# A change to a kernel

A Trainium2 kernel in raw Bass. Each change is traced through the code before it is run; then its result is given, and at the end why.

## The inputs

From the reference program:

~~~python
kernel_name = 'mk_vit_tower_postln_d2_tok_img1024_r4_68bce4'
~~~

The reference program's inputs, by name, type and shape:

~~~text
x: float32 [16, 3, 96, 96]
L0_tok_W: float32 [768, 256]
L0_tok_b: float32 [256]
L0_attn_Wq: float32 [256, 256]
L0_attn_Wk: float32 [256, 256]
L0_attn_Wv: float32 [256, 256]
L0_attn_Wo: float32 [256, 256]
L0_attn_bo: float32 [256]
L0_attn_rel_emb: float32 [32, 16]
L0_ffn_gate_w: bfloat16 [32, 256]
L0_ffn_bias: float32 [32]
L0_ffn_W1: bfloat16 [32, 256, 128]
L0_ffn_W3: bfloat16 [32, 256, 128]
L0_ffn_W2: bfloat16 [32, 128, 256]
L0_ffn_sw1: bfloat16 [128, 256]
L0_ffn_sw3: bfloat16 [128, 256]
L0_ffn_sw2: bfloat16 [256, 128]
L1_attn_w_qkv: float32 [768, 256]
L1_attn_w_out: float32 [256, 256]
L1_attn_b_out: float32 [256]
L1_ffn_phi_w: float32 [2048, 256]
L1_ffn_phi_b: float32 [2048]
L1_ffn_expert_w: float32 [64, 256, 256]
L1_ffn_expert_b: float32 [64, 256]
~~~

## The kernel

This version passes the check below. Parts that the changes do not touch are left out, as marked.

~~~python
from contextlib import ExitStack
import concourse.bass as bass
from concourse import mybir
ALU = mybir.AluOpType
ACT = mybir.ActivationFunctionType
AX = mybir.AxisListType
F32 = mybir.dt.float32
F16 = mybir.dt.float16
BF16 = mybir.dt.bfloat16
U32 = mybir.dt.uint32
P = 128
NIMG, SEQ = 16, 36
TOK = NIMG * SEQ
D = 256
KD = D // P
TILES = -(-TOK // P)
TPAD = TILES * P
LAST = TOK - (TILES - 1) * P
HEADS, DH = 16, 16
HH = HEADS // KD
GROUP = NIMG // 2
GT = GROUP * SEQ
SLOT = 64
# ... lines 24 to 27 left out
SE, SP = 64, 32
NP_ = SE * SP
NPT = NP_ // P
HALF = NP_ // 2
EPS = 1e-5
# ... lines 33 to 48 left out
CF_W = _at
# ... lines 50 to 53 left out
CB_W = _at + _at % 2
class Chain:
# ... lines 56 to 63 left out
    def link(self, ins):
        self.need(self.mark(ins))
def build(nc, a, out):
    ctx = ExitStack()
    with ctx:
# ... lines 69 to 72 left out
        bank = [ctx.enter_context(nc.psum_tensor(f"bank{i}", [P, 512], F32)) for i in range(8)]
        cf = sb("cf", [P, CF_W])
        cb = sb("cb", [P, CB_W], BF16)
# ... lines 76 to 87 left out
        hT = sb("hT", [P, KD, TPAD])
        xhi = sb("xhi", [P, KD, TPAD], F16)
        xlo = sb("xlo", [P, KD, TPAD], F16)
        stats = sb("stats", [P, 8, 6])
        mv = sb("mv", [P, 8, 2])
        ln = sb("ln", [P, 5, 8])
# ... lines 94 to 100 left out
        def carve(at, *shape):
            n = 1
            for s in shape:
                n *= s
            v = r1[:, at:at + n]
            assert at + n <= R1, (at, shape)
            if len(shape) > 1:
                names = "abcdef"[:len(shape)]
                v = v.rearrange("p (" + " ".join(names) + ") -> p " + " ".join(names),
                                **{x: s for x, s in zip(names[1:], shape[1:])})
            return v
        patches = carve(0, PATCH_K, TOK)
        tokw = carve(PATCH_K * TOK, PATCH_K, D)
        BD = carve(0, 4, GROUP, HH, SEQ)
        at = 4 * GROUP * HH * SEQ
        Vbd = carve(at, NIMG, HEADS // 2, 32); at += NIMG * HEADS // 2 * 32
        xTi = carve(at, KD, NIMG, SLOT); at += KD * NIMG * SLOT
        pads = carve(at, 2, KD, NIMG, SLOT); at += 2 * KD * NIMG * SLOT
# ... lines 119 to 126 left out
        at = low
        Qs = carve(at, 2, 4, GT); at += 8 * GT
        rt = carve(at, 2, 2, GT)
        E1 = carve(at, 3, 2, 2, 4, SEQ); at += 12 * 4 * SEQ
        dn1 = xhi[:, 0, 0:8 * SEQ].bitcast(F32).rearrange("p (a b) -> p a b", a=2)
        at = 0
# ... lines 133 to 147 left out
        at = 0
        L = carve(at, TILES, NP_); at += TILES * NP_
        phib = carve(at, NP_); at += NP_
        ebr = carve(at, 2, D); at += 2 * D
        Eb = carve(at, 4, HALF)
        CT = carve(at, 2, NPT, P); at += 2 * NPT * P
# ... lines 154 to 160 stand in the diff
        AGAIN = EW_SLOTS + AW_SLOTS + PHI_SLOTS
        def expert_at(e, n=1):
# ... lines 163 to 171 left out
        def s(name):
            if name not in S:
                S[name] = sem(name)
            return S[name]
# ... lines 176 to 183 left out
        for n in ("hT_mm hT_sb h_tr h_res xTi_ok zero_ok bias_mm bias_ok relp_ok "
                  "q_mm q_sb k_mm kbd_ok kbd_act v_mm v_sb_a v_sb_d sc_mm sc_free mx_ok sub_ok exp_ok rs_ok p_ok "
# ... lines 186 to 193 stand in the diff
        def tiles(t):
            return P if t < TILES - 1 else LAST
        def rows(b, t):
            return bank[b + t // 2][:, (t % 2) * D:(t % 2 + 1) * D]
        def piece(g, dh):
            return dh * 2 + g
        @block.sync
        def _(sp):
# ... lines 202 to 204 left out
            sp.dma_start(cf[:, :], a["cf"]).then_inc(s("ld_const"), 16)
            sp.dma_start(cb[:, :], a["cb"]).then_inc(s("ld_const"), 16)
# ... lines 207 to 217 left out
            for k in range(KD):
# ... lines 219 to 225 stand in the diff
            sp.wait_ge(s("g_st"), 16)
# ... lines 227 to 231 left out
            sp.dma_start(attn_b[:, :], a["bo1"].partition_broadcast(P)).then_inc(s("ld_bo1"), 16)
# ... lines 233 to 240 left out
            def slot_bias(n):
                for j in range(4):
                    sp.dma_start(ebr[32 * j:32 * j + 32, n % 2, :],
                                 a["expert_b"][4 * n + j].partition_broadcast(32)).then_inc(ld_eb[n % 2], 16)
# ... lines 245 to 266 left out
        def _(pe):
            mm = nc.tensor.matmul
            def proj(b, w, g, dh, src=hT):
                for k in range(KD):
# ... lines 271 to 280 stand in the diff
            def out_proj(w, signal):
                for t in range(TILES):
                    for k in range(KD):
                        m = mm(rows(0, t), oT[:, k, t * P:(t + 1) * P], aw[:, w, k, :],
                               start=(k == 0), stop=(k == KD - 1), skip_group_check=True)
                    m.then_inc(s(signal), 1)
            def turn(base):
# ... lines 288 to 294 stand in the diff
                pe.wait_ge(ld_patch[k], 32)
# ... lines 296 to 323 left out
            for dh in range(KD):
                for g in range(2):
# ... lines 326 to 345 stand in the diff
                    for im in range(2):
                        img = 2 * i + im
                        m = mm(bank[2 * (i % 2) + dh][64 * im:64 * im + 64, 0:HH * SEQ], pads[:, 0, dh, img, :],
                               BD[:, piece(img // GROUP, dh), img % GROUP].rearrange("p a b -> p (a b)"),
                               start=True, stop=True, skip_group_check=True)
# ... lines 351 to 356 stand in the diff
                    m = nc.tensor.transpose(bank[4 + hp // 4][:, (hp % 4) * P:(hp % 4 + 1) * P],
                                            Pb[:, i % 2, hp].rearrange("p a b -> p (a b)"), ident)
                m.then_inc(s("tr_mm"), 1)
            def apply0(i):
# ... lines 361 to 363 left out
                for im in range(2):
                    for hp in range(HEADS // 2):
                        m = mm(bank[6 + i % 2][32 * (hp % 4):32 * (hp % 4) + 32,
                                              (hp // 4) * 2 * SEQ + im * SEQ:(hp // 4) * 2 * SEQ + (im + 1) * SEQ],
                               Vbd[:, 2 * i + im, hp, :], PT[:, i % 2, hp, im, :],
                               start=True, stop=True, skip_group_check=True)
                m.then_inc(s("av_mm"), 1)
# ... lines 371 to 376 stand in the diff
                    apply0(i - 3)
# ... lines 378 to 381 left out
            pe.wait_ge(s("lnT_sb"), 2)
# ... lines 383 to 432 left out
            for u in range(UNITS + MOE_LAG):
# ... lines 434 to 438 left out
                if u >= MOE_LAG:
# ... lines 440 to 460 stand in the diff
                if st == 0:
                    pe.wait_ge(s("rope_ok"), 8)
                    pe.wait_ge(s("qk_act"), 8)
# ... lines 464 to 470 stand in the diff
                for kind in range(2):
                    bd = BD[:, 2 * (u % 2) + kind]
                    for im in range(2):
# ... lines 474 to 479 left out
                m.then_inc(s("s1_mm"), 1)
            def apply1(st):
                u, j = st // 4, st % 4
                g, dh = u // 2, u % 2
                pe.wait_ge(s("e1m_ok"), st + 1)
                if st >= 2:
                    pe.wait_ge(s("o1_ok"), st - 1)
                for hp in range(4):
                    to = bank[4 + 2 * (st % 2)][32 * hp:32 * hp + 32, :]
# ... lines 489 to 493 left out
                m.then_inc(s("av1_mm"), 1)
            for st in range(18):
                if st < 16:
                    scores1(st)
                if st >= 2:
# ... lines 499 to 505 stand in the diff
            def logits(u):
                hf, t = u // TILES, u % TILES
                for q in range(2):
                    n = 2 * u + q
                    if n >= 4:
                        pe.wait_ge(s("l_sb"), n - 3)
# ... lines 512 to 515 left out
                    m.then_inc(s("l_mm"), 1)
            def gather(u):
                hf, t = u // TILES, u % TILES
                pe.wait_ge(s("nD"), u + 1)
                if u == TILES:
                    pe.wait_ge(s("xt_sb"), 4)
# ... lines 522 to 534 left out
            def slots_out(n):
                pe.wait_ge(s("xtT_sb"), n + 1)
                if n >= 2:
                    pe.wait_ge(s("yt_sb"), n - 1)
                for e in range(4 * n, 4 * n + 4, EW_DMA):
                    i = e // EW_DMA
                    pe.wait_ge(ld_ew[i % len(ld_ew)], 16 * (i // len(ld_ew) + 1))
                for k in range(KD):
                    for j in range(4):
                        e = 4 * n + j
                        m = mm(bank[2 + n % 2][32 * j:32 * j + 32, 0:D], XTt[:, n % 2, k, 32 * j:32 * j + 32],
                               expert_at(e)[:, 0, k, :], start=(k == 0), stop=(k == KD - 1), skip_group_check=True)
                m.then_inc(s("yt_mm"), 1)
# ... lines 548 to 558 left out
            def combine(t):
                pe.wait_ge(s("ct_sb"), 4 * (t + 1))
                if t == 0:
                    pe.wait_ge(s("yt_sb"), NPT)
                    pe.wait_ge(s("xtT_sb"), NPT)
# ... lines 564 to 570 left out
            def slots(n0, n1):
                for n in range(n0, n1 + 1):
                    if n < n1:
                        slots_in(n)
                    if n > n0:
                        slots_out(n - 1)
# ... lines 577 to 586 stand in the diff
                if t < TILES:
                    turn_weights(t)
                combine(t - 1)
# ... lines 590 to 601 stand in the diff
                m.then_inc(s(signal), 1)
            def std(n, width):
                act.wait_ge(s("var_ok"), n)
                A(ln[:, 1, 0:width], ln[:, 0, 0:width], ACT.Sqrt).then_inc(s("std_ok"), 1)
# ... lines 606 to 611 left out
            for i in range(4):
                dh, g = i // 2, i % 2
                act.wait_ge(s("q_mm"), i + 1)
                if i == 0:
# ... lines 616 to 627 stand in the diff
                    act.wait_ge(s("av_mm"), i - 1)
                for b in range(2):
                    m = A(PT[:, i % 2, 4 * b:4 * b + 4],
                          bank[4 + b][:, :].rearrange("p (h i q) -> p h i q", h=4, i=2)[:, :, :, 0:SEQ], ACT.Copy)
                m.then_inc(s("pt_ok"), 1)
            for i in range(PAIRS + 2):
                if i < PAIRS:
                    act.wait_ge(s("sub_ok"), i + 1)
                    A(S0[:, i % 3], S0[:, i % 3], ACT.Exp).then_inc(s("exp_ok"), 1)
                if i >= 2:
                    evac_pt(i - 2)
            std(1, TILES)
# ... lines 640 to 647 stand in the diff
            def unit(u):
# ... lines 649 to 655 left out
            def high(u):
# ... lines 657 to 660 left out
                A(parts[:, u % PARTS, 0, 0:n], act_m[:, u % 3, 0:n], ACT.Copy).then_inc(s("hi_ok"), 1)
            def middle(u):
                act.wait_ge(s("rest_ok"), u + 1)
                n = unit(u)[1]
                A(parts[:, u % PARTS, 1, 0:n], act_r[:, u % 2, 0:n], ACT.Copy).then_inc(s("mid_ok"), 1)
            for u in range(UNITS + 2):
                if u < UNITS:
                    silu(u)
                if u == 1:
                    act.wait_ge(s("gT_mm"), 1)
                    A(gT[0:NEXP, 0:4 * P], bank[7][0:NEXP, :], ACT.Copy).then_inc(s("gT_sb"), 1)
                    A(gT[0:NEXP, 4 * P:TPAD], bank[0][0:NEXP, 0:P], ACT.Copy).then_inc(s("gT_sb"), 1)
                if 1 <= u <= UNITS:
                    high(u - 1)
                if u >= 2:
# ... lines 676 to 699 stand in the diff
                    act.wait_ge(s("av1_mm"), st - 2)
                for kind in range(2):
                    m = A(E1[:, st % 3, kind].rearrange("p a b c -> p (a b c)"),
                          bank[2 * (st % 2) + kind][:, 0:288], ACT.Exp, scale=SCALE)
# ... lines 704 to 713 stand in the diff
            def slots_tanh(n):
                act.wait_ge(s("xln"), n + 1)
                A(Xs[:, n, :], Xs[:, n, :], ACT.Tanh).then_inc(s("xtan"), 1)
            def slots_turned(n):
                act.wait_ge(s("xtT_mm"), n + 1)
                if n >= 2:
# ... lines 720 to 733 stand in the diff
                    if t >= 2 and b == 0:
                        act.wait_ge(s("y_mm"), t - 1)
                    A(CT[:, t % 2, 4 * b:4 * b + 4].rearrange("p a b -> p (a b)"), bank[4 + b][:, :],
                      ACT.Copy).then_inc(s("ct_sb"), 1)
# ... lines 738 to 747 stand in the diff
                    exp_c(t + 1)
                weights_turned(t)
            std(4, TILES)
        @block.vector
        def _(dve):
            V = nc.vector
            ch = Chain(dve, s("dve_chain"))
            link = ch.link
            def layernorm(n0, signal, counts, k_last):
                added = []
                for b in range(3):
                    dve.wait_ge(s(signal), counts[b])
# ... lines 760 to 766 left out
                for t in range(TILES):
                    m = V.bn_aggr(mv[:, t, :], stats[:, t, :])
                link(m)
                rstd(n0, TILES, "var_ok", "std_ok")
# ... lines 771 to 776 stand in the diff
                    m = V.bn_stats(stats[:, t, :], h[:, t, :])
# ... lines 778 to 791 stand in the diff
                m.then_inc(s(signal), 1)
            def expand(to, src):
                return V.tensor_tensor(to, src.unsqueeze(2).broadcast_to([P, GROUP, HH, SEQ]),
                                       c["head"].unsqueeze(1).unsqueeze(3).broadcast_to([P, GROUP, HH, SEQ]),
                                       ALU.mult)
            V.memset(hT[:, :, TOK:TPAD], 0.0).then_inc(s("hT_zero"), 1)
# ... lines 798 to 813 left out
            for i in range(3):
                dve.wait_ge(s("h_tr"), i + 1)
                w = 2 if i < 2 else 1
                V.tensor_tensor(h[:, 2 * i:2 * i + w, :],
# ... lines 818 to 830 stand in the diff
                    dve.wait_ge(s("p_ok"), i - 2)
# ... lines 832 to 837 left out
                V.tensor_reduce(sm0[:, i % 3, 0, :], S0[:, i % 3], AX.X, ALU.max).then_inc(s("mx_ok"), 1)
# ... lines 839 to 845 left out
                              bank[6 + i % 2][:, 0:4 * SEQ].rearrange("p (a b) -> p a b", a=KD)).then_inc(s("oT_ok"), 1)
# ... lines 847 to 862 stand in the diff
                                 ALU.add))
# ... lines 864 to 884 left out
            def product(u):
# ... lines 886 to 889 left out
                V.tensor_tensor(act_p[:, u % 2, 0:n], bank[4 + 2 * (u % 2)][:, 0:n], act_s[:, u % 2, 0:n],
                                ALU.mult).then_inc(s("p1_ok"), 1)
            def rest(u):
                n = CHUNKS[u % 2][1]
                dve.wait_ge(s("hi_ok"), u + 1)
                V.tensor_tensor(act_r[:, u % 2, 0:n], act_m[:, u % 3, 0:n], parts[:, u % PARTS, 0, 0:n],
                                ALU.subtract).then_inc(s("rest_ok"), 1)
            def low_part(u):
                n = CHUNKS[u % 2][1]
                dve.wait_ge(s("mid_ok"), u + 1)
                V.tensor_tensor(parts[:, u % PARTS, 2, 0:n], act_r[:, u % 2, 0:n], parts[:, u % PARTS, 1, 0:n],
                                ALU.subtract).then_inc(s("parts_ok"), 1)
            for u in range(UNITS + 2):
# ... lines 903 to 905 left out
                    low_part(u - 2)
# ... lines 907 to 930 stand in the diff
                u, j = st // 4, st % 4
                g, dh = u // 2, u % 2
                dve.wait_ge(s("av1_mm"), st + 1)
                link(V.reciprocal(dn1[:, st % 2, :], bank[5 + 2 * (st % 2)][:, 0:2 * SEQ]))
# ... lines 935 to 955 stand in the diff
                                     ALU.add))
                link(V.reciprocal(smC[:, t, 1, :], smC[:, t, 1, :]))
                V.tensor_tensor(L[:, t, :].rearrange("p (n s) -> p n s", s=SP),
                                L[:, t, :].rearrange("p (n s) -> p n s", s=SP),
                                smC[:, t, 1, :].unsqueeze(1).broadcast_to([P, SE, SP]),
                                ALU.mult).then_inc(s("nC"), 1)
            def add_d(u):
                hf, t = u // TILES, u % TILES
                if u == 0:
                    dve.wait_ge(s("ld_phib"), 16)
                for q in range(2):
                    o = hf * HALF + q * 512
                    dve.wait_ge(s("l_mm"), 2 * u + q + 1)
                    V.tensor_tensor(L[:, t, o:o + 512], bank[(2 * u + q) % 4][:, :], phib[:, o:o + 512],
                                    ALU.add).then_inc(s("l_sb"), 1)
                dve.wait_ge(s("l_sb"), 2 * u + 2)
                V.tensor_reduce(smD[:, u % 2, 0, :],
                                L[:, t, hf * HALF:(hf + 1) * HALF].rearrange("p (n s) -> p n s", s=SP), AX.X,
                                ALU.max).then_inc(s("mD"), 1)
            def sum_d(u):
                dve.wait_ge(s("eD"), u + 1)
                if u >= 2:
                    dve.wait_ge(s("nD"), u - 1)
                link(V.tensor_reduce(smD[:, u % 2, 1, :], Eb[:, u % 4].rearrange("p (n s) -> p n s", s=SP), AX.X,
                                     ALU.add))
                V.reciprocal(smD[:, u % 2, 1, :], smD[:, u % 2, 1, :]).then_inc(s("rD"), 1)
            def slots_stats(hf):
                dve.wait_ge(s("xt_mm"), TILES * (hf + 1))
                for b in range(4):
                    V.tensor_scalar(Xs[:, 8 * hf + 2 * b:8 * hf + 2 * b + 2, :],
# ... lines 986 to 1004 stand in the diff
                    dve.wait_ge(ld_eb[n % 2], 64 * (n // 2 + 1))
                    V.tensor_tensor(Yt[:, n, :], bank[2 + n % 2][:, 0:D], ebr[:, n % 2, :], ALU.add)\
                        .then_inc(s("yt_sb"), 1)
            for u in range(2 * TILES + 1):
                if u == TILES + 2:
# ... lines 1010 to 1023 stand in the diff
            for t in range(2, TILES):
                sum_c(t)
            for t in range(TILES):
                k = tiles(t)
                dve.wait_ge(s("y_mm"), t + 1)
                V.tensor_tensor(h[0:k, t, :], bank[t % 2][0:k, 0:D], h[0:k, t, :], ALU.add).then_inc(s("y_sb"), 1)
# ... lines 1030 to 1033 left out
            for t in range(TILES):
                V.tensor_scalar(h[:, t, :], h[:, t, :], mv[:, t, 0:1], ln[:, 2, t:t + 1], ALU.subtract,
                                ALU.mult).then_inc(s("fin_ok"), 1)
        @block.gpsimd
        def _(pool):
            G = nc.gpsimd
            pool.wait_ge(s("hT_mm"), 4)
            G.memset(pads[:, 0, :, :, SEQ:SLOT], 0.0).then_inc(s("zero_ok"), 1)
# ... lines 1042 to 1064 left out
            for u in range(UNITS):
# ... lines 1066 to 1069 left out
                if e == 0:
                    G.tensor_copy(act_m[:, u % 3, 0:n], act_p[:, u % 2, 0:n]).then_inc(s("m_ok"), 1)
                    continue
                pool.wait_ge(ld_g[(e - 1) % 3], 16 * ((e - 1) // 3 + 1))
                G.tensor_tensor(act_m[:, u % 3, 0:n], act_p[:, u % 2, 0:n], gbc[:, (e - 1) % 3, t0:t0 + n],
                                ALU.mult).then_inc(s("m_ok"), 1)
            pool.wait_ge(s("w2_used"), UNITS)
            G.memset(pads[:, :, :, :, SEQ:SLOT], 0.0).then_inc(s("zero_ok"), 1)
            G.memset(xTi[:, :, :, SEQ:SLOT], 0.0)
            G.memset(Vbd[:, :, :, :], 0.0).then_inc(s("zero_ok"), 1)
            for dh in range(KD):
# ... lines 1081 to 1101 stand in the diff
                                ALU.mult).then_inc(s("q1p_ok"), 1)
            rotated1(0)
            rotated1(1)
            for st in range(16):
                pool.wait_ge(s("e1_ok"), st + 1)
                v = E1[:, st % 3, 0].rearrange("p a b c -> p (a b) c")
                G.tensor_tensor(v, v, c["keep"].unsqueeze(1).broadcast_to([P, 8, SEQ]), ALU.mult)\
                    .then_inc(s("e1m_ok"), 1)
# ... lines 1110 to 1113 left out
            def sub_d(u):
                hf, t = u // TILES, u % TILES
                pool.wait_ge(s("mD"), u + 1)
                if u >= 4:
                    pool.wait_ge(s("xt_mm"), u - 3)
# ... lines 1119 to 1121 left out
            def norm_d(u):
                pool.wait_ge(s("rD"), u + 1)
                G.tensor_tensor(by_expert(Eb[:, u % 4]), by_expert(Eb[:, u % 4]),
                                smD[:, u % 2, 1, :].unsqueeze(2).broadcast_to([P, HALF // SP, SP]),
                                ALU.mult).then_inc(s("nD"), 1)
            def sub_c(t):
                pool.wait_ge(s("mC"), t + 1)
                pool.wait_ge(s("sD"), TILES + t + 1)
                G.tensor_tensor(by_expert(L[:, t, :]), by_expert(L[:, t, :]),
                                smC[:, t, 0, :].unsqueeze(1).broadcast_to([P, SE, SP]),
                                ALU.subtract).then_inc(s("sC"), 1)
# ... lines 1133 to 1139 left out
            for t in range(1, TILES):
                sub_c(t)
# ... lines 1142 to 1148 stand in the diff
    def f(n):
        return cf[:, CF[n][0]:CF[n][0] + CF[n][1]]
# ... lines 1151 to 1176 left out
def kernel(**inputs):
    import numpy as _np
    import concourse.bacc as _bacc
    from concourse import mybir as _mybir
    from concourse.bass_utils import run_bass_kernel_spmd as _run
# ... lines 1182 to 1189 stand in the diff
        return _np.concatenate(up + [w2], axis=2)
    qkv = i["L1_attn_w_qkv"].T
    q1, k1, v1 = qkv[:, 0:D], qkv[:, D:2 * D], qkv[:, 2 * D:3 * D]
    cf, cb = constants(_np)
    host = {
# ... lines 1195 to 1197 left out
        "bo0": i["L0_attn_bo"], "rel_emb": i["L0_attn_rel_emb"],
        "gate_w": i["L0_ffn_gate_w"].T, "route_b": i["L0_ffn_bias"],
# ... lines 1200 to 1206 stand in the diff
        "cf": cf, "cb": cb.astype(i["L0_ffn_gate_w"].dtype),
    }
# ... lines 1209 to 1218 left out
~~~

## The check

Each version is built for the chip and then run in the instruction-level simulator with its race detector on. The run must end, and the outputs must be finite and agree with the reference within bounds. A version can fail by a data race, a semaphore race, a deadlock, NaN or inf, wrong values, a read of memory that it has not written, or a refusal by the build. The simulator fills memory that was never written with NaN and refuses most reads of bytes that still belong to an earlier tile. The race detector takes semaphore waits and drains, with what follows from them, as order. Queue order serves between TensorE's matmuls and transposes, except in the row-tile case below; on another engine it does not order a compute instruction's write after an earlier compute instruction's read, whatever the distance. It also counts as data races, when nothing orders them, two engines on one PSUM bank and 32-partition quadrant, reads included; two matmuls from different row tiles of one tiling mode into one bank and quadrant; and two Pool instructions in which different Q7 cores both read or both write the same 16 partitions, the cores being counted from each operand's start partition. A wait on an engine's compute instruction covers its earlier compute instructions. Most reads of SBUF or PSUM bytes last written under another tensor's name are refused, padding included.

## Change 1, to the kernel above

~~~diff
--- before.py
+++ after.py
@@ -154,7 +154,7 @@
         XTt = carve(at, 2, KD, P); at += 2 * KD * P
         Yt = carve(at, NPT, D); at += NPT * D
         smD = carve(at, 2, 2, HALF // SP); at += 4 * HALF // SP
-        smC = carve(at, TILES, 2, SP); at += 2 * TILES * SP
+        smC = carve(at, TILES, 3, SP); at += 3 * TILES * SP
         Xs = Yt
         phi_slots = phi[:, :, :].rearrange("p k n -> p (k n)").rearrange("p (s k h) -> p s k h", k=KD, h=D)
         AW_SLOTS, PHI_SLOTS = 6, NP_ // D
@@ -186,8 +186,8 @@
                   "tr_mm pt_ok av_mm oT_ok wo_mm r_ok var_ok std_ok ln_ok lnT_mm lnT_sb "
                   "route_mm route_sc mask_ok pos_mm g_ok gT_mm gT_sb g_st ab_mm silu_ok p1_ok m_ok hi_ok rest_ok "
                   "mid_ok parts_ok w2_used "
-                  "x1T qk_mm qk_act qk_dve rope_ok rope_free x1i q1d_ok q1p_ok v1_mm v1_a v1_d s1_mm e1_ok e1m_ok av1_mm o1_ok "
-                  "wo1_mm l_mm l_sb mD sD eD rD nD xt_mm xt_sb mC sC eC rC nC xvar xstd xln xtan xtT_mm xtT_sb "
+                  "qk_mm qk_act rope_ok x1i q1a_ok q1d_ok q1p_ok v1_mm v1_a v1_d s1_mm e1_ok e1m_ok av1_mm o1_ok "
+                  "wo1_mm pC l_mm l_sb mD sD eD rD nD xt_mm xt_sb mC sC eC rC nC xvar xstd xln xtan xtT_mm xtT_sb "
                   "yt_mm yt_sb ct_mm ct_sb y_mm y_sb fin_ok hT_zero xhi_ok").split():
             s(n)
         block = ctx.enter_context(nc.Block())
@@ -219,7 +219,7 @@
                 sp.dma_start(phi[:, k, :], a["phi_w"][k * P:(k + 1) * P, :]).then_inc(s("ld_phi"), 16)
             sp.wait_ge(s("wo_mm"), TILES)
             sp.wait_ge(s("h_res"), 3)
-            for i, n in enumerate(("wq1", "wqs1", "wk1", "wks1", "wv1", "wo1")):
+            for i, n in enumerate(("wq1", "wk1", "wv1", "wo1")):
                 sp.dma_start(aw[:, i], a[n].rearrange("(k p) n -> p k n", p=P)).then_inc(s("ld_attn1"), 16)
             sp.wait_ge(s("gT_sb"), 2)
             sp.dma_start(gT_dram, gT[0:NEXP, 0:TOK]).then_inc(s("g_st"), 16)
@@ -271,10 +271,10 @@
                     m = mm(bank[b][:, 0:GT], aw[:, w, k, dh * P:(dh + 1) * P], src[:, k, g * GT:(g + 1) * GT],
                            start=(k == 0), stop=(k == KD - 1))
                 return m
-            def values(w, b, signal):
+            def values(w, b, signal, first=0):
                 for j in range(2):
                     for k in range(KD):
-                        m = mm(bank[b][:, j * D:(j + 1) * D],
+                        m = mm(bank[first + b][:, j * D:(j + 1) * D],
                                xTi[:, k, 4 * b + 2 * j:4 * b + 2 * j + 2, :].rearrange("p i t -> p (i t)"),
                                aw[:, w, k, :], start=(k == 0), stop=(k == KD - 1), skip_group_check=True)
                 m.then_inc(s(signal), 1)
@@ -288,7 +288,7 @@
                 for t in range(TILES):
                     pe.wait_ge(s("ln_ok"), base + t + 1)
                     for dh in range(KD):
-                        to = bank[3 + dh][:, t * P:(t + 1) * P] if t < 4 else bank[5][:, dh * P:(dh + 1) * P]
+                        to = bank[3 + dh][:, t * P:(t + 1) * P] if t < 4 else bank[5 + dh][:, 0:P]
                         m = nc.tensor.transpose(to, h[:, t, dh * P:(dh + 1) * P], ident)
                 m.then_inc(s("lnT_mm"), 1)
             for k in range(PATCH_K):
@@ -326,20 +326,17 @@
                     proj(piece(g, dh), 0, g, dh).then_inc(s("q_mm"), 1)
             pe.wait_ge(s("h_res"), 3)
             pe.wait_ge(s("bias_ok"), 1)
-            for dh in range(KD):
-                for g in range(2):
+            for g in range(2):
+                for dh in range(KD):
                     proj(4 + piece(g, dh), 1, g, dh).then_inc(s("k_mm"), 1)
-            pe.wait_ge(s("xTi_ok"), 2)
-            for b in range(4):
-                pe.wait_ge(s("q_sb"), b + 1)
-                values(2, b, "v_mm")
             def scores0(i):
                 if i == 0:
                     pe.wait_ge(s("q_sb"), 4)
-                    pe.wait_ge(s("kbd_ok"), 3)
+                    pe.wait_ge(s("kbd_ok"), 1)
                     pe.wait_ge(s("kbd_act"), 1)
-                    pe.wait_ge(s("v_sb_a"), 4)
-                    pe.wait_ge(s("v_sb_d"), 4)
+                if i == GROUP // 2:
+                    pe.wait_ge(s("kbd_ok"), 2)
+                    pe.wait_ge(s("kbd_act"), 2)
                 if i >= 2:
                     pe.wait_ge(s("sc_free"), i - 1)
                 for dh in range(KD):
@@ -351,6 +348,9 @@
                 m.then_inc(s("sc_mm"), 1)
             def turn0(i):
                 pe.wait_ge(s("p_ok"), i + 1)
+                if i == 0:
+                    pe.wait_ge(s("v_sb_a"), 4)
+                    pe.wait_ge(s("v_sb_d"), 4)
                 if i >= 1:
                     pe.wait_ge(s("pt_ok"), i)
                 for hp in range(HEADS // 2):
@@ -371,6 +371,13 @@
             for i in range(PAIRS + 3):
                 if i < PAIRS:
                     scores0(i)
+                if i == 1:
+                    pe.wait_ge(s("xTi_ok"), 2)
+                    for b in range(4):
+                        pe.wait_ge(s("kbd_ok"), 1 + b % 2)
+                        if b >= 2:
+                            pe.wait_ge(s("kbd_act"), b - 1)
+                        values(2, b, "v_mm", 4)
                 if 2 <= i < PAIRS + 2:
                     turn0(i - 2)
                 if i >= 3:
@@ -440,21 +447,14 @@
                     down(u - MOE_LAG)
             turn(TILES)
             pe.wait_ge(s("lnT_sb"), 4)
-            pe.wait_ge(s("ld_attn1"), 96)
+            pe.wait_ge(s("ld_attn1"), 64)
             for n in range(8):
                 g, dh = n % 2, (n // 2) % 2
-                if n >= 4:
-                    pe.wait_ge(s("qk_act"), n - 3)
-                    pe.wait_ge(s("qk_dve"), n - 3)
-                for w in range(2):
-                    m = proj(2 * (n % 4) + w, 2 * (n // 4) + w, g, dh)
-                m.then_inc(s("qk_mm"), 1)
+                proj(n, n // 4, g, dh).then_inc(s("qk_mm"), 1)
             pe.wait_ge(s("x1i"), 2)
             for b in range(4):
-                if b % 2 == 0:
-                    pe.wait_ge(s("qk_act"), 5 + b // 2)
-                    pe.wait_ge(s("qk_dve"), 5 + b // 2)
-                values(4, b, "v1_mm")
+                pe.wait_ge(s("qk_act"), b + 1)
+                values(2, b, "v1_mm")
             def scores1(st):
                 u, j = st // 4, st % 4
                 g, dh = u // 2, u % 2
@@ -464,7 +464,7 @@
                     pe.wait_ge(s("v1_a"), 4)
                     pe.wait_ge(s("v1_d"), 4)
                 if j == 0:
-                    pe.wait_ge(s("q1d_ok"), u + 1)
+                    pe.wait_ge(s("q1a_ok" if u < 2 else "q1d_ok"), u % 2 + 1)
                     pe.wait_ge(s("q1p_ok"), u + 1)
                 if st >= 2:
                     pe.wait_ge(s("e1_ok"), st - 1)
@@ -499,7 +499,7 @@
                     apply1(st - 2)
             pe.wait_ge(s("o1_ok"), 16)
             pe.wait_ge(s("e1_ok"), 16)
-            out_proj(5, "wo1_mm")
+            out_proj(3, "wo1_mm")
             turn(2 * TILES)
             pe.wait_ge(s("lnT_sb"), 6)
             pe.wait_ge(s("ld_phi"), 32)
@@ -577,10 +577,11 @@
             for u in range(2 * TILES + 2):
                 if u < 2 * TILES:
                     logits(u)
+                if u == 2 * TILES:
+                    pe.wait_ge(s("l_sb"), 4 * TILES)
+                    slots(0, NPT // 2)
                 if u >= 2:
                     gather(u - 2)
-            pe.wait_ge(s("l_sb"), 4 * TILES)
-            slots(0, NPT // 2)
             turn_weights(0)
             slots(NPT // 2, NPT)
             for t in range(1, TILES + 1):
@@ -590,12 +591,12 @@
         @block.scalar
         def _(act):
             A = nc.scalar.activation
-            def scaled_copies(to, src, n, width):
+            def scaled_copies(to, src):
                 for hd in range(HH):
                     m = A(to[:, :, hd, :], src, ACT.Copy, scale=c["head"][:, hd:hd + 1])
                 return m
-            def values_evac(b, im, signal):
-                v = bank[b][64 * im:64 * im + 64, :].rearrange("p (j h a d) -> p j h a d", j=2, a=2, d=DH)
+            def values_evac(b, im, signal, first=0):
+                v = bank[first + b][64 * im:64 * im + 64, :].rearrange("p (j h a d) -> p j h a d", j=2, a=2, d=DH)
                 for par in range(2):
                     to = Vbd[64 * par:64 * par + 64, 4 * b:4 * b + 4].rearrange("p (j i) h d -> p j i h d", i=2)
                     m = A(to[:, :, im, :, DH * par:DH * par + DH], v[:, :, :, par, :], ACT.Copy)
@@ -616,12 +617,13 @@
                     act.wait_ge(s("zero_ok"), 4)
                 A(pads[:, 0, dh, g * GROUP:(g + 1) * GROUP, 0:SEQ],
                   bank[i][:, 0:GT].rearrange("p (i t) -> p i t", i=GROUP), ACT.Copy, scale=SCALE).then_inc(s("q_sb"), 1)
-            act.wait_ge(s("k_mm"), 4)
-            scaled_copies(BD[:, 3], bank[7][:, 0:GT].rearrange("p (i t) -> p i t", i=GROUP), 0, 0)\
-                .then_inc(s("kbd_act"), 1)
-            for j in range(4):
-                act.wait_ge(s("v_mm"), j + 1)
-                values_evac(j, 0, "v_sb_a")
+            for g in range(2):
+                act.wait_ge(s("k_mm"), 2 * g + 2)
+                scaled_copies(BD[:, piece(g, 1)], bank[4 + piece(g, 1)][:, 0:GT].rearrange("p (i t) -> p i t", i=GROUP))\
+                    .then_inc(s("kbd_act"), 1)
+            for b in range(4):
+                act.wait_ge(s("v_mm"), b + 1)
+                values_evac(b, 0, "v_sb_a", 4)
             def evac_pt(i):
                 act.wait_ge(s("tr_mm"), i + 1)
                 if i >= 2:
@@ -640,8 +642,7 @@
             act.wait_ge(s("lnT_mm"), 1)
             for dh in range(KD):
                 A(xhi[:, dh, 0:4 * P], bank[3 + dh][:, :], ACT.Copy)
-                m = A(xhi[:, dh, 4 * P:TPAD], bank[5][:, dh * P:(dh + 1) * P], ACT.Copy)
-            m.then_inc(s("xhi_ok"), 1)
+                A(xhi[:, dh, 4 * P:TPAD], bank[5 + dh][:, 0:P], ACT.Copy).then_inc(s("xhi_ok"), 1)
             act.wait_ge(s("route_mm"), 1)
             A(rsc[:, 1], bank[7][:, 0:TILES * NEXP].rearrange("p (t e) -> p t e", t=TILES),
               ACT.Sigmoid).then_inc(s("route_sc"), 1)
@@ -676,24 +677,28 @@
                     middle(u - 2)
             std(2, TILES)
             act.wait_ge(s("lnT_mm"), 2)
-            for dh in range(KD):
-                A(hT[:, dh, 0:4 * P], bank[3 + dh][:, :], ACT.Copy)
-                m = A(hT[:, dh, 4 * P:TPAD], bank[5][:, dh * P:(dh + 1) * P], ACT.Copy)
-                m.then_inc(s("lnT_sb"), 1)
+            A(hT[:, 0, 0:4 * P], bank[3][:, :], ACT.Copy)
+            A(hT[:, 0, 4 * P:TPAD], bank[5][:, 0:P], ACT.Copy).then_inc(s("lnT_sb"), 1)
+            def plain1(u):
+                src = Qs[:, 1, u, :].rearrange("p (i t) -> p i t", i=GROUP)
+                scaled_copies(BD[:, 2 * u + 1], src).then_inc(s("q1a_ok"), 1)
             for n in range(8):
                 g, dh = n % 2, (n // 2) % 2
-                act.wait_ge(s("qk_dve"), n + 1)
-                src = bank[2 * (n % 4)][:, 0:GT]
+                act.wait_ge(s("qk_mm"), n + 1)
+                src = bank[n][:, 0:GT]
                 if n < 4:
                     A(Qs[:, 1, 2 * g + dh, :], src, ACT.Copy).then_inc(s("qk_act"), 1)
                 else:
                     if n == 4:
+                        act.wait_ge(s("qk_act"), 4)
+                        plain1(0)
                         act.wait_ge(s("zero_ok"), 6)
                     A(pads[:, 1, dh, g * GROUP:(g + 1) * GROUP, 0:SEQ], src.rearrange("p (i t) -> p i t", i=GROUP),
                       ACT.Copy).then_inc(s("qk_act"), 1)
             for j in range(4):
                 act.wait_ge(s("v1_mm"), j + 1)
                 values_evac(j, 0, "v1_a")
+            plain1(1)
             for st in range(16):
                 act.wait_ge(s("s1_mm"), st + 1)
                 if st >= 3:
@@ -704,10 +709,8 @@
                 m.then_inc(s("e1_ok"), 1)
             std(3, TILES)
             act.wait_ge(s("lnT_mm"), 3)
-            for dh in range(KD):
-                A(hT[:, dh, 0:4 * P], bank[3 + dh][:, :], ACT.Copy)
-                m = A(hT[:, dh, 4 * P:TPAD], bank[5][:, dh * P:(dh + 1) * P], ACT.Copy)
-                m.then_inc(s("lnT_sb"), 1)
+            A(hT[:, 0, 0:4 * P], bank[3][:, :], ACT.Copy)
+            A(hT[:, 0, 4 * P:TPAD], bank[5][:, 0:P], ACT.Copy).then_inc(s("lnT_sb"), 1)
             def exp_c(t):
                 act.wait_ge(s("sC"), t + 1)
                 A(L[:, t, :], L[:, t, :], ACT.Exp).then_inc(s("eC"), 1)
@@ -720,14 +723,15 @@
                     act.wait_ge(s("yt_mm"), n - 1)
                 A(XTt[:, n % 2].rearrange("p a b -> p (a b)"), bank[n % 2][:, 0:D], ACT.Copy).then_inc(s("xtT_sb"), 1)
             def slots(hf):
-                act.wait_ge(s("xvar"), hf + 1)
-                A(ln[:, 1, 0:8], ln[:, 0, 0:8], ACT.Sqrt).then_inc(s("xstd"), 1)
                 n0 = hf * NPT // 2
                 for n in range(n0 - 2, n0 + NPT // 2):
                     if n >= n0:
                         slots_turned(n)
                     if n + 2 < n0 + NPT // 2:
                         slots_tanh(n + 2)
+            def slots_std(hf):
+                act.wait_ge(s("xvar"), hf + 1)
+                A(ln[:, 1, 0:8], ln[:, 0, 0:8], ACT.Sqrt).then_inc(s("xstd"), 1)
             def weights_turned(t):
                 for b in range(4):
                     act.wait_ge(s("ct_mm"), 4 * t + b + 1)
@@ -738,10 +742,13 @@
             for u in range(2 * TILES):
                 act.wait_ge(s("sD"), u + 1)
                 A(Eb[:, u % 4, :], Eb[:, u % 4, :], ACT.Exp).then_inc(s("eD"), 1)
+                if u == 2 * TILES - 3:
+                    slots_std(0)
+            slots(0)
             exp_c(0)
-            slots(0)
             exp_c(1)
             weights_turned(0)
+            slots_std(1)
             slots(1)
             for t in range(1, TILES):
                 if t + 1 < TILES:
@@ -771,6 +778,10 @@
                 for t in range(TILES):
                     V.tensor_scalar(h[:, t, :], h[:, t, :], mv[:, t, 0:1], ln[:, 2, t:t + 1], ALU.subtract,
                                     ALU.mult).then_inc(s("ln_ok"), 1)
+            def turned(n):
+                dve.wait_ge(s("lnT_mm"), n)
+                V.tensor_copy(hT[:, 1, 0:4 * P], bank[4][:, :])
+                V.tensor_copy(hT[:, 1, 4 * P:TPAD], bank[6][:, 0:P]).then_inc(s("lnT_sb"), 1)
             def statistics(t0, n, after):
                 ch.need(after)
                 for t in range(t0, t0 + n):
@@ -778,14 +789,17 @@
                 ch.link(m)
             def rstd(n, w, sv, ss):
                 V.tensor_scalar(ln[:, 0, 0:w], mv[:, 0:w, 1], EPS, None, ALU.add).then_inc(s(sv), 1)
+                newton(n, w, ss, sv, n)
+            def newton(n, w, ss, sv, nv):
+                dve.wait_ge(s(sv), nv)
                 dve.wait_ge(s(ss), n)
                 link(V.reciprocal(ln[:, 2, 0:w], ln[:, 1, 0:w]))
                 link(V.tensor_tensor(ln[:, 3, 0:w], ln[:, 2, 0:w], ln[:, 2, 0:w], ALU.mult))
                 link(V.tensor_tensor(ln[:, 3, 0:w], ln[:, 3, 0:w], ln[:, 0, 0:w], ALU.mult))
                 link(V.tensor_scalar(ln[:, 3, 0:w], ln[:, 3, 0:w], -0.5, 1.5, ALU.mult, ALU.add))
                 link(V.tensor_tensor(ln[:, 2, 0:w], ln[:, 2, 0:w], ln[:, 3, 0:w], ALU.mult))
-            def values_evac(b, im, signal):
-                v = bank[b][64 * im:64 * im + 64, :].rearrange("p (j h a d) -> p j h a d", j=2, a=2, d=DH)
+            def values_evac(b, im, signal, first=0):
+                v = bank[first + b][64 * im:64 * im + 64, :].rearrange("p (j h a d) -> p j h a d", j=2, a=2, d=DH)
                 for par in range(2):
                     to = Vbd[64 * par:64 * par + 64, 4 * b:4 * b + 4].rearrange("p (j i) h d -> p j i h d", i=2)
                     m = V.tensor_copy(to[:, :, im, :, DH * par:DH * par + DH], v[:, :, :, par, :])
@@ -818,13 +832,10 @@
                                 bank[4 + i % 2][:, 0:w * D].rearrange("p (t d) -> p t d", t=w),
                                 attn_b[:, :].unsqueeze(1).broadcast_to([P, w, D]), ALU.add).then_inc(s("h_res"), 1)
             dve.wait_ge(s("hT_mm"), 4)
-            for i in range(3):
-                dve.wait_ge(s("k_mm"), i + 1)
-                expand(BD[:, i], bank[4 + i][:, 0:GT].rearrange("p (i t) -> p i t", i=GROUP)).then_inc(s("kbd_ok"), 1)
-            dve.wait_ge(s("zero_ok"), 4)
-            for j in range(4):
-                dve.wait_ge(s("v_mm"), j + 1)
-                values_evac(j, 1, "v_sb_d")
+            for g in range(2):
+                dve.wait_ge(s("k_mm"), 2 * g + 1)
+                expand(BD[:, piece(g, 0)], bank[4 + piece(g, 0)][:, 0:GT].rearrange("p (i t) -> p i t", i=GROUP))\
+                    .then_inc(s("kbd_ok"), 1)
             def add0(i):
                 dve.wait_ge(s("sc_mm"), i + 1)
                 if i >= 3:
@@ -847,16 +858,21 @@
             for i in range(PAIRS + 4):
                 if i < PAIRS:
                     add0(i)
+                if i == 1:
+                    dve.wait_ge(s("zero_ok"), 4)
+                    for b in range(4):
+                        dve.wait_ge(s("v_mm"), b + 1)
+                        values_evac(b, 1, "v_sb_d", 4)
                 if 1 <= i <= PAIRS:
                     sum0(i - 1)
                 if i >= 4:
                     out0(i - 4)
             layernorm(1, "wo_mm", (2, 4, 5), P)
             dve.wait_ge(s("lnT_mm"), 1)
-            dve.wait_ge(s("xhi_ok"), 1)
             for dh in range(KD):
+                dve.wait_ge(s("xhi_ok"), dh + 1)
                 V.tensor_tensor(xlo[:, dh, 0:4 * P], bank[3 + dh][:, :], xhi[:, dh, 0:4 * P], ALU.subtract)
-                V.tensor_tensor(xlo[:, dh, 4 * P:TPAD], bank[5][:, dh * P:(dh + 1) * P], xhi[:, dh, 4 * P:TPAD],
+                V.tensor_tensor(xlo[:, dh, 4 * P:TPAD], bank[5 + dh][:, 0:P], xhi[:, dh, 4 * P:TPAD],
                                 ALU.subtract).then_inc(s("lnT_sb"), 1)
             dve.wait_ge(s("route_sc"), 1)
             link(V.tensor_tensor(rsc[:, 2], rsc[:, 1], route_b[:, :].unsqueeze(1).broadcast_to([P, TILES, NEXP]),
@@ -907,24 +923,30 @@
                 if 1 <= u <= UNITS:
                     rest(u - 1)
             layernorm(2, "w2_used", (UNITS,) * 3, LAST)
+            turned(2)
+            swap = [i ^ 1 for i in range(32)]
+            def by_image(v):
+                return v.rearrange("p (i t) -> p i t", i=GROUP)
             for n in range(8):
-                dve.wait_ge(s("qk_mm"), n + 1)
-                if n >= 2:
-                    dve.wait_ge(s("rope_ok"), n - 1)
-                for w, tab in ((0, "cos"), (1, "sin")):
-                    m = V.tensor_tensor(rt[:, n % 2, w].rearrange("p (i t) -> p i t", i=GROUP),
-                                        bank[2 * (n % 4) + w][:, 0:GT].rearrange("p (i t) -> p i t", i=GROUP),
-                                        c[tab].unsqueeze(1).broadcast_to([P, GROUP, SEQ]), ALU.mult)
-                m.then_inc(s("qk_dve"), 1)
+                g, dh = n % 2, (n // 2) % 2
+                dve.wait_ge(s("qk_act"), n + 1)
+                if n < 4:
+                    src, to = by_image(Qs[:, 1, 2 * g + dh, :]), by_image(Qs[:, 0, 2 * g + dh, :])
+                else:
+                    src, to = (pads[:, kind, dh, g * GROUP:(g + 1) * GROUP, 0:SEQ] for kind in (1, 0))
+                if n == 4:
+                    dve.wait_ge(s("zero_ok"), 6)
+                swapped, turned_x = by_image(rt[:, n % 2, 0]), by_image(rt[:, n % 2, 1])
+                V.tensor_tensor(turned_x, src, c["cos"].unsqueeze(1).broadcast_to([P, GROUP, SEQ]), ALU.mult)
+                link(V.stream_shuffle(swapped, src, swap))
+                link(V.tensor_tensor(swapped, swapped, c["sin"].unsqueeze(1).broadcast_to([P, GROUP, SEQ]), ALU.mult))
+                V.tensor_tensor(to, turned_x, swapped, ALU.add).then_inc(s("rope_ok"), 1)
             dve.wait_ge(s("zero_ok"), 6)
             for j in range(4):
                 dve.wait_ge(s("v1_mm"), j + 1)
                 values_evac(j, 1, "v1_d")
             def plain1(u):
-                if u >= 2:
-                    dve.wait_ge(s("s1_mm"), 4 * (u - 1))
-                if u == 0:
-                    dve.wait_ge(s("qk_act"), 4)
+                dve.wait_ge(s("s1_mm"), 4 * (u - 1))
                 expand(BD[:, 2 * (u % 2) + 1], Qs[:, 1, u, :].rearrange("p (i t) -> p i t", i=GROUP))\
                     .then_inc(s("q1d_ok"), 1)
             def out1(st):
@@ -935,21 +957,24 @@
                 o = (g * GROUP + 2 * j) * SEQ
                 V.tensor_tensor(oT[:, dh, o:o + 2 * SEQ], bank[4 + 2 * (st % 2)][:, 0:2 * SEQ], dn1[:, st % 2, :],
                                 ALU.mult).then_inc(s("o1_ok"), 1)
-            plain1(0)
-            plain1(1)
             for st in range(17):
                 if st >= 1:
                     out1(st - 1)
-                if st % 4 == 0 and 4 <= st < 12:
+                if st in (4, 8):
                     plain1(st // 4 + 1)
             dve.wait_ge(s("ld_bo1"), 16)
             for t in range(TILES):
                 m = V.tensor_tensor(h[:, t, :], h[:, t, :], attn_b[:, :], ALU.add)
             link(m)
             layernorm(3, "wo1_mm", (2, 4, 5), P)
-            def max_c(t):
-                V.tensor_reduce(smC[:, t, 0, :], L[:, t, :].rearrange("p (n s) -> p s n", s=SP), AX.X,
-                                ALU.max).then_inc(s("mC"), 1)
+            turned(3)
+            def max_c(t, hf):
+                V.tensor_reduce(smC[:, t, 2 * hf, :],
+                                L[:, t, hf * HALF:(hf + 1) * HALF].rearrange("p (n s) -> p s n", s=SP), AX.X,
+                                ALU.max).then_inc(s("pC"), 1)
+                if hf:
+                    dve.wait_ge(s("pC"), TILES + t + 1)
+                    V.tensor_tensor(smC[:, t, 0, :], smC[:, t, 0, :], smC[:, t, 2, :], ALU.max).then_inc(s("mC"), 1)
             def sum_c(t):
                 dve.wait_ge(s("eC"), t + 1)
                 link(V.tensor_reduce(smC[:, t, 1, :], L[:, t, :].rearrange("p (n s) -> p s n", s=SP), AX.X,
@@ -986,19 +1011,21 @@
                                     bank[4 + b][:, :].rearrange("p (n d) -> p n d", n=2), -33000.0, 65000.0,
                                     ALU.max, ALU.min).then_inc(s("xt_sb"), 1)
                 dve.wait_ge(s("xt_sb"), 4 * (hf + 1))
-            def slots_norm(hf):
+            def slots_variance():
                 for n in range(8):
-                    m = V.bn_stats(stats[:, n, :], Xs[:, 8 * hf + n, :])
+                    m = V.bn_stats(stats[:, n, :], Xs[:, slots_at[0] + n, :])
                 link(m)
                 for n in range(8):
                     m = V.bn_aggr(mv[:, n, :], stats[:, n, :])
                 link(m)
-                rstd(hf + 1, 8, "xvar", "xstd")
+                slots_at[0] += 8
+                V.tensor_scalar(ln[:, 0, 0:8], mv[:, 0:8, 1], EPS, None, ALU.add).then_inc(s("xvar"), 1)
+            slots_at = [0]
+            def slots_norm(hf):
+                newton(hf + 1, 8, "xstd", "xvar", hf + 1)
                 for n in range(8):
-                    m = V.tensor_scalar(Xs[:, 8 * hf + n, :], Xs[:, 8 * hf + n, :], mv[:, n, 0:1], ln[:, 2, n:n + 1],
-                                    ALU.subtract, ALU.mult)
-                    m.then_inc(s("xln"), 1)
-                dve.wait_ge(s("xln"), 8 * (hf + 1))
+                    V.tensor_scalar(Xs[:, 8 * hf + n, :], Xs[:, 8 * hf + n, :], mv[:, n, 0:1], ln[:, 2, n:n + 1],
+                                    ALU.subtract, ALU.mult).then_inc(s("xln"), 1)
             def slots_out(hf):
                 for n in range(hf * NPT // 2, (hf + 1) * NPT // 2):
                     dve.wait_ge(s("yt_mm"), n + 1)
@@ -1010,14 +1037,18 @@
                     slots_stats(0)
                 if u < 2 * TILES:
                     add_d(u)
+                if u == 2 * TILES - 2:
+                    slots_variance()
+                if u == 2 * TILES - 1:
+                    slots_norm(0)
                 if u >= 1:
                     sum_d(u - 1)
-                if u > TILES:
-                    max_c(u - TILES - 1)
-            slots_norm(0)
+                if u < 2 * TILES:
+                    max_c(u % TILES, u // TILES)
+            slots_out(0)
             sum_c(0)
             slots_stats(1)
-            slots_out(0)
+            slots_variance()
             slots_norm(1)
             sum_c(1)
             slots_out(1)
@@ -1081,21 +1112,10 @@
                 pool.wait_ge(s("lnT_sb"), 4)
                 G.tensor_copy(xTi[:, dh, :, 0:SEQ], hT[:, dh, 0:TOK].rearrange("p (i t) -> p i t", i=NIMG))\
                     .then_inc(s("x1i"), 1)
-            for n in range(8):
-                g, dh = n % 2, (n // 2) % 2
-                pool.wait_ge(s("qk_dve"), n + 1)
-                if n < 4:
-                    to = Qs[:, 0, 2 * g + dh, :]
-                    x, y = rt[:, n % 2, 0], rt[:, n % 2, 1]
-                else:
-                    to = pads[:, 0, dh, g * GROUP:(g + 1) * GROUP, 0:SEQ]
-                    x, y = (rt[:, n % 2, w].rearrange("p (i t) -> p i t", i=GROUP) for w in range(2))
-                G.tensor_tensor(to, x, y, ALU.add).then_inc(s("rope_ok"), 1)
             def rotated1(u):
                 if u >= 2:
                     pool.wait_ge(s("s1_mm"), 4 * (u - 1))
-                if u == 0:
-                    pool.wait_ge(s("rope_ok"), 4)
+                pool.wait_ge(s("rope_ok"), (1, 3, 2, 4)[u])
                 src = Qs[:, 0, u, :].rearrange("p (i t) -> p i t", i=GROUP)
                 G.tensor_tensor(BD[:, 2 * (u % 2)], src.unsqueeze(2).broadcast_to([P, GROUP, HH, SEQ]),
                                 c["head"].unsqueeze(1).unsqueeze(3).broadcast_to([P, GROUP, HH, SEQ]),
@@ -1142,7 +1162,7 @@
 def vit_tower(nc, *args):
     build(nc, dict(zip(NAMES, args[:-1])), args[-1])
 NAMES = ["patches", "tok_w", "tok_b", "wq0", "wk0", "wv0", "wo0", "bo0", "rel_emb", "gate_w", "route_b", "moe_w",
-         "wq1", "wqs1", "wk1", "wks1", "wv1", "wo1", "bo1", "phi_w", "phi_b", "expert_w", "expert_b", "cf", "cb"]
+         "wq1", "wk1", "wv1", "wo1", "bo1", "phi_w", "phi_b", "expert_w", "expert_b", "cf", "cb"]
 def constants(np):
     cf = np.zeros((P, CF_W), np.float32)
     cb = np.zeros((P, CB_W), np.float32)
@@ -1182,8 +1202,6 @@
     i = {n: _np.asarray(v) for n, v in inputs.items()}
     side = int(round(SEQ ** 0.5))
     px = 16
-    def partners(w):
-        return w.reshape(D, D // 2, 2)[:, :, ::-1].reshape(D, D)
     def expert(w1, w3, w2):
         n = w1.shape[0]
         up = [w.reshape(n, KD, P, P).transpose(0, 2, 1, 3).reshape(n, P, KD * P) for w in (w1, w3)]
@@ -1200,7 +1218,7 @@
         "moe_w": _np.concatenate([
             expert(i["L0_ffn_sw1"].T[None], i["L0_ffn_sw3"].T[None], i["L0_ffn_sw2"].T[None]),
             expert(i["L0_ffn_W1"], i["L0_ffn_W3"], i["L0_ffn_W2"])]),
-        "wq1": q1, "wqs1": partners(q1), "wk1": k1, "wks1": partners(k1), "wv1": v1,
+        "wq1": q1, "wk1": k1, "wv1": v1,
         "wo1": i["L1_attn_w_out"].T, "bo1": i["L1_attn_b_out"],
         "phi_w": i["L1_ffn_phi_w"].T, "phi_b": i["L1_ffn_phi_b"],
         "expert_w": i["L1_ffn_expert_w"], "expert_b": i["L1_ffn_expert_b"],
~~~

### Trace

**Step 1. Hunks in order.**
- `smC` grows from 2 to 3 rows. The semaphore list drops `x1T qk_dve rope_free` and adds `q1a_ok pC`.
- Four layer 1 weights are loaded instead of six. `values` takes `first`. `turn` puts tile 4 in banks 5 and 6.
- PE layer 0: K order is g-major, and values move to banks 4-7 after `scores0(1)`.
- PE layer 1: eight projections go to banks 0-7, values use `aw` 2, and the output uses `aw` 3.
- PE slots: `slots(0, 8)` moves before `gather(8)`.
- ACT: `kbd_act` counts two, `xhi_ok` counts two, hT half 0 only, `plain1(0/1)`, and a separate `slots_std`.
- DVE: `turned`, `newton`, rope with `stream_shuffle`, split `max_c`, and split variance/norm.
- Pool: the rope loop is gone and the `rotated1` waits change. Host: partner weights are gone.

**Step 2. Space.** The last layout sums to L 10240 + phib 2048 + ebr 512 + CT 4096 + XTt 512 + Yt 4096 + smD 128 + smC 480 = 22112 elements. R1 is left out. BD, Vbd, xTi and pads end at 19456. If `low` lies there, E1 (2304 + 1728 more) ends at 23488, and that already fits. The growth is 640 bytes, and nothing printed contradicts it.

**Step 3. Layer 0 keys.** K goes to bank 4 (g0,dh0), 6 (g0,dh1), 5 (g1,dh0), 7 (g1,dh1).
- DVE waits `2 * g + 1`: k_mm 1 for bank 4, 3 for bank 5.
- ACT waits `2 * g + 2`: k_mm 2 for bank 6, 4 for bank 7.
- `scores0(0..3)` touch images 0-7, so BD 0 and 2, covered by `kbd_ok` 1 and `kbd_act` 1. At i = 4 both waits become 2. The counts agree.

**Step 4. Layer 0 values.** Are banks 4-7 free?
- b=0 waits kbd_ok 1 (bank 4), b=1 kbd_ok 2 (bank 5), b=2 kbd_act 1 (bank 6), b=3 kbd_act 2 (bank 7). Each wait is the reader of that bank.
- ACT evacuates partitions 0-63 and DVE 64-127, which are different quadrants.
- `turn0(0)` overwrites banks 4 and 5 after `v_sb_a` 4 and `v_sb_d` 4. `apply0(0)` comes later on PE, so Vbd and banks 6-7 are covered.
- Cycle? ACT waits v_mm before its first Exp. PE reaches values after `scores0(1)`, which needs no `sc_free`, and DVE needs only sc_mm 2 before evacuating. No cycle. DVE waits `zero_ok` 4 before writing Vbd.

**Step 5. Tile 4 in banks 5 and 6.** Bank 6 was last read by `out0`, the MoE `product` or `out1`, all on DVE before `ln_ok`. For xhi/xlo, ACT on dh=1 reads banks 4 and 6 while DVE on dh=0 reads 3 and 5; `xhi_ok` `dh + 1` keeps them apart. `lnT_sb` goes 2, then +1 ACT and +1 DVE; the waits for 4 and 6 need every increment. Pool's read of hT half 1 precedes `turned(3)` through x1i, PE and v1_mm.

**Step 6. Layer 1 projections.** `proj(n, n//4, g, dh)` fills banks 0-7, each read only by ACT. `values(2, b)` writes bank b after `qk_act` b+1. `scores1(0)` waits qk_act 8, rope_ok 8, v1_a 4 and v1_d 4, covering the banks of scores and apply. Four DMAs give 64; indices 2 and 3 are wv1 and wo1.

**Step 7. Rope.** For n=0, DVE waits qk_act 1 and reads Qs[1,0]; for n=4 it reads pads[1] and writes pads[0]. Is `rt[:, n%2]` rewritten while n-2's add still reads it? The links inside n-1 wait on instructions after that add, so it is complete. The sin product follows the linked shuffle, and the add follows another link that also covers `turned_x`. The mask `i ^ 1` within 32 partitions yields the partner that the swapped weight columns gave. The operands are SBUF fp32 and the Trainium skill names a 32-way shuffle on this engine; it does not state the builder's argument rules. E1 starts at the same offset as rt, yet ACT writes E1 only after s1_mm 1, behind rope_ok 8.

**Step 8. BD in layer 1.** rope_ok order for n=0..3 is Qs index 0, 2, 1, 3; `(1, 3, 2, 4)[u]` matches. ACT writes BD 1 after its own `qk_act` 4, then BD 3 after its value evacuation. PE waits q1a_ok 1, 2, then q1d_ok 1, 2. DVE rewrites BD 1 after s1_mm 4 and BD 3 after s1_mm 8. Both reuse orders hold, and ACT starts after lnT_mm 2, past all MoE reads of that region.

**Step 9. Column maxima.** u=0..4 write row 0 (pC 1-5), u=5..9 write row 2 (pC 6-10). The wait `TILES + t + 1` is 6 for t=0 and 10 for t=4, covering both inputs. `mC` follows the merge and Pool's `sub_c` waits for it. Each half of L is complete through the l_sb wait in `add_d`.

**Step 10. Slot statistics.** DVE: u=7 `slots_stats(0)`, u=8 variance, u=9 norm. Could ACT's `slots_std(0)` after u=7 stall? xvar 1 needs add_d(8), hence logits(8), behind gather(5), which needs nD 6 and xt_sb 4. Those need only eD 6. It proceeds; add_d(9) needs gather(6), nD 7 and eD 7, also done. `newton` waits xvar and xstd. The dropped xln wait is replaced by links before mv or ln is rewritten; Yt over Xs is ordered by xln, ACT, PE, yt_mm.

**Step 11. Slots before gather(8).** Banks 0-3 are free by l_sb 20. PE needs xtan from ACT `slots(0)`, fed at DVE u=9. DVE u=10 needs eD 10, whose Pool step needs xt_mm 6, already met, so DVE reaches `slots_out(0)`. Then gather(8) and (9) run, and DVE's `slots_stats(1)` reads banks 4-7 after xt_mm 10. ACT takes ct_mm 1-4, then xvar 2; the order closes without a cycle.

**Step 12. `turn_weights(0)`.** It writes banks 4-7. Formerly `slots_stats(1)` came before `slots_out(0)`, so PE's yt_sb waits already implied those reads were done. Now they do not, and sum_c(0) precedes the reads. An xt_sb 8 wait would be needed inside `turn_weights`, whose lines 548-558 are left out. Nor are the SP expert-load waits printed. No printed line shows a fault.

**Step 13. Weighing.** Every printed count, bank and buffer reuse closes. The riskiest new access is the weight transposes into banks 4-7 against DVE's second-half evacuation, which rests on unseen lines; if unguarded it would be a data race. Next is the rope scratch reuse, closed by `link(V.stream_shuffle(swapped, src, swap))`. The forecast is a pass.

Verdict before the run: it passes the check (chance of passing: 77 in 100).

### Result

The version passed the check.

## Why change 1 passed

A near version deadlocked:

~~~text
DeadlockException: Deadlock detected!
simulate(): machine quiescent with 8 timeline(s) still parked — deadlock:
  Core 0: DVE waits for ACT, ACT waits for PE, PE waits for DVE.
  Core 0: DVE is stuck at I-5132 (TensorReduce, kernel.py:980): eC (Sem227) is 1 and must be >= 2. ACT I-3928 (Activation, kernel.py:716) would add 1, but comes 10 instructions after I-3912, where ACT is stuck; 3 more instructions would add to it.
  Core 0: ACT is stuck at I-3912 (EventSemaphore, just before kernel.py:724): xtT_mm (Sem234) is 12 and must be >= 13. PE I-2821 (Matmult, kernel.py:533) would add 1, but comes 11 instructions after I-2809, where PE is stuck; 3 more instructions would add to it.
[cut]
~~~

From that version to this one:

~~~diff
--- before.py
+++ after.py
@@ -747,8 +747,8 @@
             slots(0)
             exp_c(0)
+            exp_c(1)
             weights_turned(0)
             slots_std(1)
             slots(1)
-            exp_c(1)
             for t in range(1, TILES):
                 if t + 1 < TILES:
~~~

The easiest break was the ring ACT, PE, DVE around the second half of the slots. DVE runs `slots_norm(1)`, `sum_c(1)`, `slots_out(1)` in that order, and `sum_c(1)` waits `eC` 2, which `exp_c(1)` supplies. The line that keeps this right is `exp_c(1)`, placed before `weights_turned(0)` and `slots(1)` on ACT. This change rearranges the calls beside it.

The near version has it after `slots(1)`. `yt_sb` then stays at 8, because `slots_out(1)` on DVE lies behind `sum_c(1)`. PE interleaves `slots_in(n)` with `slots_out(n - 1)`. After `slots_in(11)` it enters `slots_out(10)`, which needs `yt_sb` 9. So `xtT_mm` stops at 12 while ACT in `slots_turned(12)` needs 13, and ACT never reaches `exp_c(1)`. The message prints exactly this: DVE with `eC` 1 of 2, ACT with `xtT_mm` 12 of 13, PE waiting for DVE. PE's semaphore is cut off; `yt_sb` follows from the code. The deciding rule is the code's own: a queue stopped at a wait does not reach its later increments.

In the passing order `eC` reaches 2 before `slots(1)`, so `sum_c(1)` ends and `slots_out(1)` can feed PE. The rest of the change was likewise accepted in the simulator, which says nothing of a chip.

The trace in hindsight. The forecast was right. Step 11 had to decide the case, but it was thin there: "the order closes without a cycle" never mentions `exp_c(1)`, `eC` 2 or the `yt_sb` 9 wait, so the trace does not close the ring that the near version shows. Steps 3, 6, 8, 9 and 10 recount correctly. Step 12 left a doubt about banks 4-7 in `turn_weights(0)` and rested on left-out lines, as did part of the space sum in step 2. The result settles that the detector reported no race there and that the build accepted the size and the `stream_shuffle` arguments; which unseen line orders the banks stays unknown.

To carry over. When calls are reordered on one engine around a two-deep exchange between PE, ACT and DVE, check for each wait that stands ahead of the consuming engine's own part of the exchange that its increment comes before the exchange's later trips on the supplying engine; here, with `sum_c(1)` ahead of `slots_out(1)` on DVE, `exp_c(1)` had to precede `slots(1)`.
